# A change to a kernel

A Trainium2 kernel in raw Bass. Each change is traced through the code before it is run; then its result is given, and at the end why.

## The inputs

The reference program's inputs, by name, type and shape:

~~~text
x: float32 [6250, 64]
src: int32 [206250]
dst: int32 [206250]
edge_weight: float32 [206250]
L0_gnn_W1_rel: float32 [64, 64]
L0_gnn_W1_root: float32 [64, 64]
L0_gnn_b1: float32 [64]
L0_gnn_W2_rel: float32 [64, 64]
L0_gnn_W2_root: float32 [64, 64]
L0_gnn_b2: float32 [64]
L1_gnn_Qw0: float32 [64, 64]
L1_gnn_Qb0: float32 [64]
L1_gnn_Ww0: float32 [64, 128]
L1_gnn_Wb0: float32 [64]
L1_gnn_Qw1: float32 [64, 64]
L1_gnn_Qb1: float32 [64]
L1_gnn_Ww1: float32 [64, 128]
L1_gnn_Wb1: float32 [64]
L2_gnn_W1: float32 [64, 64]
L2_gnn_b1: float32 [64]
L2_gnn_W2: float32 [64, 64]
L2_gnn_b2: float32 [64]
L3_gnn_W1: float32 [128, 64]
L3_gnn_b1: float32 [64]
L3_gnn_W2: float32 [64, 64]
L3_gnn_b2: float32 [64]
~~~

## The kernel

This version passes the check below. Parts that the changes do not touch are left out, as marked.

~~~python
import numpy as np
import concourse.bass as bass
from concourse import mybir
from concourse.alu_op_type import AluOpType as ALU
F32, I32, BF16 = mybir.dt.float32, mybir.dt.int32, mybir.dt.bfloat16
ACT = mybir.ActivationFunctionType
AX = mybir.AxisListType
PE_ENGINE, ACT_ENGINE, DVE_ENGINE = (
    mybir.EngineType.PE, mybir.EngineType.Activation, mybir.EngineType.DVE)
P = 128
N_NODES, N_EDGES, D = 6250, 206250, 64
BLOCKS = -(-N_NODES // P)
# ... lines 13 to 40 left out
NWIN = BLOCKS * WPB
WCH = -(-NWIN // P)
PAIRS = WCH * HALVES
CW = BLOCKS + 1
WG, OCT = 4, 16
# ... lines 46 to 51 left out
CHUNK_OCTS = P // OCT
PER_CHUNK, PER_BLOCK = P // WG, WPB // WG
HOTS, PSETS, FETCHES = 4, 3, 3
# ... lines 55 to 57 left out
WRONGS = WCH * P * P - N_EDGES
# ... lines 59 to 90 left out
class Steps:
    def __init__(self, engine, sem):
        self.engine, self.sem, self.n = engine, sem, 0
    def __call__(self, instruction):
        instruction.then_inc(self.sem, 1)
        self.n = self.n + 1
        self.engine.wait_ge(self.sem, self.n)
    def loop(self, begin, end, each, body):
        first = self.n
        with self.engine.Fori(begin, end) as i:
            self.n = first + (i - begin) * each
            body(i)
        self.n = first + (end - begin) * each
def chunk_blocks(c):
    return PER_BANK * (c // 2) + CH * (c % 2), CH if c % 2 == 0 else PER_BANK - CH
def build(nc, x_in, src_in, dst_in, w_in, edges_in, halves_in, firsts_in, coarse_in, mats_in, rows_in, qb_in, e2b_in, out):
    from contextlib import ExitStack
    ctx = ExitStack()
    with ctx:
# ... lines 110 to 113 left out
        sem = sems_of(ctx)
# ... lines 115 to 154 left out
        with scope:
# ... lines 156 to 165 left out
            fetch = sb("fetch", [P, FETCHES, 2, HALVES, 3, CAP], I32)
# ... lines 167 to 171 left out
            nums = sb("nums", [P, 2, 2, P, 2], BF16)
            parts_w = sb("parts_w", [P, 2, P, 3, 2], BF16)
            weight_w = sb("weight_w", [P, 2, P])
            left_w = sb("left_w", [P, P])
# ... lines 176 to 182 left out
            block_most = left_w[:, 0:BLOCKS]
            bad = left_w[:, D:D + 4]
# ... lines 185 to 193 left out
            before = sb("before", [P, P])
# ... lines 195 to 278 left out
        d_loop = kept[:, 14 * P:15 * P]
        d_next = kept[:, 15 * P:16 * P]
        slot_low = kept[:, :].bitcast(BF16).rearrange("p (b n two) -> p b n two", n=BUCKETS, two=2)
        REC_FIELDS_AT, RECS_AT = STREAMS * PIECE_B, ARENA - 6 * RCH * P
        CONV_SUMS_AT = REC_FIELDS_AT + 12 * P
        BACK_SUMS_AT = PIECE_SLOTS * PIECE_B
        NO_USE_AT = CONV_SUMS_AT + 8 * BANK
        rec_fields = halfwords(REC_FIELDS_AT, 6 * P).rearrange("p (a k e) -> p a k e", a=2, k=3)
        recs = halfwords(RECS_AT, 3 * RCH * P).rearrange("p (k t) -> p k t", k=3)
        w_pieces = words(0, W_SLOTS * PIECE * QUAD * P).rearrange("p (a t n) -> p a t n", a=W_SLOTS, t=QUAD)
        SORT_AT = 4 * W_SLOTS * PIECE * QUAD * P
        MARKS_B, R_B, V_B = 2 * TPB * BUCKETS, 2 * TPB * P, 4 * TPB * BUCKETS
        marks = halfwords(SORT_AT, 2 * TPB * BUCKETS).rearrange("p (a m) -> p a m", a=2)
        runs = halfwords(SORT_AT + 2 * MARKS_B, 2 * TPB * BUCKETS).rearrange("p (a m) -> p a m", a=2)
        rank_hot = halfwords(SORT_AT + 4 * MARKS_B, TPB * P).rearrange("p (k n) -> p k n", k=TPB)
        fields = halfwords(SORT_AT + 4 * MARKS_B + R_B, 2 * TPB * BUCKETS)\
            .rearrange("p (k f n) -> p k f n", k=TPB, f=2)
        assert SORT_AT + 4 * MARKS_B + R_B + V_B <= RECS_AT and NO_USE_AT + 2 * BANK <= SORT_AT
        assert BACK_SUMS_AT + 12 * BANK <= RECS_AT
        tail = tab[:, 1, BLOCKS * D + 2 * QUAD * P:].bitcast(BF16)
        beside = pairs_d[:, :, :, :].rearrange("p a b f -> p (a b f)").bitcast(BF16)
        homes = (beside, tail)
        base_of = [t[:, 0:4 * BUCKETS].rearrange("p (a n two) -> p a n two", a=2, two=2) for t in homes]
        pairs_of = [t[:, 200:200 + 12 * TPB].rearrange("p (a k t two) -> p a k t two", a=2, k=3, two=2) for t in homes]
        grid_of = [t[:, 632:632 + 4 * BUCKETS].rearrange("p (a n) -> p a n", a=2) for t in homes]
        turned_of = [t[:, 832:832 + 2 * P].rearrange("p (a n) -> p a n", a=2) for t in homes]
        low_early = beside[:, 1088:1088 + 2 * EARLY_SORTS * BUCKETS].rearrange("p (a n two) -> p a n two", n=BUCKETS, two=2)
        def low_home(i):
            return low_early[:, i] if i < EARLY_SORTS else slot_low[:, SORTED[i], :, :]
        def base_s(i):
            return base_of[i >= EARLY_SORTS][:, i % 2]
        def rec_pairs(i):
            return pairs_of[i >= EARLY_SORTS][:, i % 2]
        def grid_b(i):
            return grid_of[i >= EARLY_SORTS][:, i % 2]
        def grid_t(i):
            return turned_of[i >= EARLY_SORTS][:, i % 2]
        pieces = halfwords(0, PIECE_SLOTS * PIECE * QUAD * P)\
            .rearrange("p (a t n) -> p a t n", a=PIECE_SLOTS, t=QUAD)
        mean_sums = tab[:, 1, BLOCKS * D:BLOCKS * D + 2 * QUAD * P].rearrange("p (a n) -> p a n", a=2)
        conv_sums, back_sums = (words(at, 2 * BANK).rearrange("p (a n) -> p a n", a=2)
                                for at in (CONV_SUMS_AT, BACK_SUMS_AT))
        conv_lows = pairs_d[:, :, :, :].rearrange("p a b f -> p (a b f)")[:, 2 * BANK:3 * BANK]
        back_lows = words(BACK_SUMS_AT + 8 * BANK, BANK)
        no_use = (halfwords(NO_USE_AT, BANK),
                  pairs_d[:, :, :, :].rearrange("p a b f -> p (a b f)").bitcast(BF16)[:, 1408:1408 + BANK])
        first_cells = kept[:, 0:len(COUNTED[0]) * BLOCKS].rearrange("p (g s) -> p g s", s=BLOCKS)
        last_cells = kept[:, 16 * P:16 * P + len(COUNTED[1]) * BLOCKS].rearrange("p (g s) -> p g s", s=BLOCKS)
        fetch_idx = qT[:, :, :].rearrange("p a n -> p (a n)")[:, 0:len(GATHERED) * TPB].bitcast(I32)\
            .rearrange("p (b k) -> p b k", k=TPB)
        fetched3 = tab[:, 0, 0:FETCH_SETS * GT * X3 // 2].bitcast(BF16)\
            .rearrange("p (a t f) -> p a t f", a=FETCH_SETS, t=GT)
        ring_b = halfwords(0, ROWS_AHEAD * GT * 2 * P).rearrange("p (a t f n) -> p a t f n", a=ROWS_AHEAD, f=2, n=P)
        HOT_AT = 2 * ROWS_AHEAD * GT * 2 * P
        tgt_hot = halfwords(HOT_AT, HOT_SETS * GT * P).rearrange("p (a t n) -> p a t n", a=HOT_SETS, n=P)
        H_AT = HOT_AT + 2 * HOT_SETS * GT * P
        h_e = words(H_AT, 2 * BANK).rearrange("p (a n) -> p a n", a=2)
        MSG_AT = H_AT + 8 * BANK
        msg_e = halfwords(MSG_AT, MSG_SETS * GT * X3).rearrange("p (a t k f) -> p a t k f", a=MSG_SETS, t=GT, k=3)
        REST_AT = MSG_AT + 2 * MSG_SETS * GT * X3
        rest_e = words(REST_AT, 2 * BANK).rearrange("p (a n) -> p a n", a=2)
        BIAS_AT, B3_AT = REST_AT + 8 * BANK, ARENA - 2 * BLOCKS * X3
        b2_parts = halfwords(BIAS_AT, BANK)
        b2_left = rest[:, 0, 0:2, :]
        b2_part = rest[:, 0, 2, 0:D // 2].bitcast(BF16)
        b2_mask = rest[:, 0, 3, 0:3]
        tgt3 = halfwords(B3_AT, BLOCKS * X3).rearrange("p (b f) -> p b f", f=X3)
        assert BIAS_AT + 2 * BANK <= B3_AT and BACK_SUMS_AT + 12 * BANK <= BIAS_AT
        acc = ctx.enter_context(nc.psum_tensor("acc", [P, 8 * BANK], F32))
        spare = acc[:, NBANK * BANK:]
        def bank(k):
            return acc[:, k * BANK:(k + 1) * BANK]
        def by_node(t):
            return t.rearrange("p (k n) -> p k n", n=BANK)[:, :, 0:PER_BANK * ACC]\
                .rearrange("p k (j f) -> p k j f", f=ACC)
        sums = by_node(acc[:, 0:NBANK * BANK])
        def mat(name):
            return mats[:, MATS.index(name), :]
        def bias(name, n):
            i = ROWS.index(name)
# ... lines 359 to 364 stand in the diff
        fetched = [sem(f"fetched{s}") for s in range(FETCHES)]
        columns_made, hots_made, group_built, group_laid = (
            sem("columns_made"), sem("hots_made"), sem("group_built"), sem("group_laid"))
        line_stored = [sem(f"line_stored{s}") for s in range(2)]
        block_counted, counts_copied = sem("block_counted"), sem("counts_copied")
        wrongs_summed, wrongs_total, flags_known, build_over = (
            sem("wrongs_summed"), sem("wrongs_total"), sem("flags_known"), sem("build_over"))
        nodes_ready, turned, turned_out = sem("nodes_ready"), sem("turned"), sem("turned_out")
        q_sums, q_biased, q_ready = sem("q_sums"), sem("q_biased"), sem("q_ready")
        dense_sums, dense_out = sem("dense_sums"), sem("dense_out")
        edge_sums, edge_hidden = sem("edge_sums"), sem("edge_hidden")
        msg_sums, msg_ready = sem("msg_sums"), sem("msg_ready")
        root_in, root_out, done, stored = sem("root_in"), sem("root_out"), sem("done"), sem("stored")
        dve_node_step = sem("dve_node_step")
        scope = ExitStack()
        with scope:
            sem = sems_of(scope)
            table_stored = sem("table_stored")
            idx_staged, hot_ready, group_used = sem("idx_staged"), sem("hot_ready"), sem("group_used")
            gathered = [sem(f"gathered{s}") for s in range(SLOTS)]
            low_loaded = [sem(f"low_loaded{s}") for s in range(SLOTS)]
            q_copied, tile_sums, tile_added = sem("q_copied"), sem("tile_sums"), sem("tile_added")
            dve_step, pool_step = sem("dve_step"), sem("pool_step")
            map_made, map_stored, map_loaded = sem("map_made"), sem("map_stored"), sem("map_loaded")
            in_dst, in_edges, g_consts = sem("in_dst"), sem("in_edges"), sem("g_consts")
            recs_cleared, rank_turn, dve_sort_step = sem("recs_cleared"), sem("rank_turn"), sem("dve_sort_step")
            sent = [sem(f"sent{s}") for s in range(SLOTS)]
            padded, pad_stored = sem("padded"), sem("pad_stored")
            counted, base_sums = sem("counted"), sem("base_sums")
            recs_made, recs_staged = sem("recs_made"), sem("recs_staged")
            scattered = [sem(f"scattered{s}") for s in range(SLOTS)]
            slots_loaded, derived = sem("slots_loaded"), sem("derived")
            low_turned, low_copied, low_stored = sem("low_turned"), sem("low_copied"), [
                sem(f"low_stored{s}") for s in range(SLOTS)]
            rows_cleared = sem("rows_cleared")
            rows_loaded = [sem(f"rows_loaded{s}") for s in range(SLOTS)]
            deg_summed, pos2_made = sem("deg_summed"), sem("pos2_made")
        scope = ExitStack()
        with scope:
            sem = sems_of(scope)
            streamed = [sem(f"streamed{s}") for s in range(STREAMS)]
            act_counted, dve_counted = sem("act_counted"), sem("dve_counted")
            lows_laid = sem("lows_laid")
            counts_made, counts_summed = sem("counts_made"), sem("counts_summed")
            w2_cleared, w2_here, b2_here = sem("w2_cleared"), sem("w2_here"), sem("b2_here")
            ends_found, recs_shaped, recs_turned, recs_laid = (
                sem("ends_found"), sem("recs_shaped"), sem("recs_turned"), sem("recs_laid"))
            ends_fetched = [sem(f"ends_fetched{s}") for s in range(2)]
            pairs_made, hot_fields = sem("pairs_made"), sem("hot_fields")
            rows_kept = [sem(f"rows_kept{s}") for s in range(2)]
            fetch_known, low_paired, table3_stored = sem("fetch_known"), sem("low_paired"), sem("table3_stored")
            row_fetched = [sem(f"row_fetched{s}") for s in range(FETCH_SETS)]
            marked, base_summed, base_kept = sem("marked"), sem("base_summed"), sem("base_kept")
            ranked, placed, slots_kept, grid_turned, grid_laid = (
                sem("ranked"), sem("placed"), sem("slots_kept"), sem("grid_turned"), sem("grid_laid"))
            grid_stored = [sem(f"grid_stored{s}") for s in range(2)]
            row_here = [sem(f"row_here{s}") for s in range(ROWS_AHEAD)]
            row_marked, tgt_marked = sem("row_marked"), sem("tgt_marked")
            msg_high, msg_rest, msg_mid = sem("msg_high"), sem("msg_rest"), sem("msg_mid")
            group_summed, edge_block_taken = sem("group_summed"), sem("edge_block_taken")
            b2_ready = sem("b2_ready")
            piece_in = [sem(f"piece_in{s}") for s in range(PIECE_SLOTS)]
            piece_used = sem("piece_used")
            w_here = [sem(f"w_here{s}") for s in range(W_SLOTS)]
            sums_laid, sums_turned, sums_taken = sem("sums_laid"), sem("sums_turned"), sem("sums_taken")
            counts_read = sem("counts_read")
        CONV1, CONV2, MEAN1, MEAN2, TO_SRC, BY_SRC, EDGE = range(7)
        GATHER_NO = {CONV1: 0, CONV2: 1, MEAN1: 2, MEAN2: 3, EDGE: 4}
        STAGE_NO = {CONV1: 0, CONV2: 1, MEAN1: 2, MEAN2: 3, TO_SRC: 4, EDGE: 5}
        ROOT_NO = {CONV2: 0, MEAN1: 4, MEAN2: 7, BY_SRC: 13, EDGE: 20}
        DEGREE_ROOT = 3
        TABLE_OF = {0: 0, 1: 1, 2: 0, 3: 1, 5: 0}
        def irregular(engine, yes=True):
            engine.wait_ge(flags_known, 1)
            k = 0 if yes else 1
            return engine.If(engine.value_load(flags[0:1, k:k + 1], min_val=0, max_val=1) > 0)
        def sync_build(sp):
            sp.dma_start(coarse[:, :], coarse_in.partition_broadcast(P)).then_inc(in_firsts, 16)
            sp.dma_start(x[:, :], x_in).then_inc(in_nodes, 16)
            sp.dma_start(mats[:, :, :], mats_in).then_inc(in_weights, 16)
            sp.dma_start(rows[:, :, :], rows_in.partition_broadcast(P)).then_inc(in_weights, 16)
            with nc.allow_non_contiguous_dma(reason="two numbers for each partition"):
                sp.dma_start(qb[:, :], qb_in).then_inc(in_weights, 16)
            sp.dma_start(bi_stack[0:D, :], mats_in[:, MATS.index("bi1"), :]).then_inc(in_weights, 16)
            sp.dma_start(bi_stack[D:2 * D, :], mats_in[:, MATS.index("bi2"), :]).then_inc(in_weights, 16)
            sp.dma_start(e2[0:D, :], mats_in[:, MATS.index("e2"), :]).then_inc(in_weights, 16)
            sp.dma_start(e2[D:ROW, :], e2b_in).then_inc(in_weights, 16)
            for b in range(BLOCKS):
                sp.wait_ge(group_laid, PER_BLOCK * (b + 1))
                sp.dma_start(a_d[b], a_line[:, b % 2, :]).then_inc(line_stored[b % 2], 16)
                sp.dma_start(w_d[b], w_line[:, b % 2, :]).then_inc(line_stored[b % 2], 16)
            for j in range(2):
                sp.wait_ge(line_stored[j], 32 * -(-(BLOCKS - j) // 2))
            sp.sem_inc(build_over, 1)
        def gpsimd_build(pool):
            def iota(t, pattern, step):
                pool.iota(t, pattern, base=0, channel_multiplier=step,
                          allow_small_or_imprecise_dtypes=True).then_inc(iotas, 1)
            iota(node_no[:, :], [[P, PAIRS]], 1)
            iota(row_iota[:, :], [[1, P]], 0)
            iota(part_iota[:, :], [[1, 1]], 1)
            iota(block_iota[:, :], [[1, BK]], 0)
            iota(tile_iota[:, :], [[P, RCH]], 1)
            def fine_lines(b0, b1, which):
                for b in range(b0, b1):
# ... lines 470 to 481 stand in the diff
                for j in range(2):
                    for h in range(HALVES):
                        b = c * HALVES + h
                        pool.indirect_dma_start(
# ... lines 486 to 491 stand in the diff
        def vector_build(dve):
            v = nc.vector
            step = Steps(dve, build_step)
            def coarse_rows():
                step(v.tensor_tensor(below[:, :, 0:COARSE],
                                     coarse[:, None, :].to_broadcast([P, PAIRS, COARSE]),
                                     node_no[:, :].unsqueeze(2).to_broadcast([P, PAIRS, COARSE]), ALU.is_lt))
                step(v.tensor_reduce(coarse_row[:, :], below[:, :, 0:COARSE], AX.X, ALU.add))
                step(v.tensor_scalar(coarse_row[:, :], coarse_row[:, :], -1.0, 0.0, ALU.add, ALU.max))
                v.tensor_copy(coarse_i[:, :], coarse_row[:, :]).then_inc(coarse_found, 1)
            def fine_rows(b0, b1, which):
                of = slice(b0, b1)
                dve.wait_ge(fine_fetched[which], 16 * (b1 - b0))
                step(v.tensor_tensor(below_fine[:, 0:b1 - b0, :], fine[:, of, :],
                                     node_no[:, of].unsqueeze(2).to_broadcast([P, b1 - b0, FINE]), ALU.is_lt))
                step(v.tensor_reduce(before_first[:, of], below_fine[:, 0:b1 - b0, :], AX.X, ALU.add))
                step(v.scalar_tensor_tensor(before_first[:, of], coarse_row[:, of], float(FINE), before_first[:, of],
                                            ALU.mult, ALU.add))
                v.tensor_scalar(row_of[:, of, 0], before_first[:, of], -1.0, 0.0, ALU.add, ALU.max)
                v.tensor_scalar(row_of[:, of, 1], before_first[:, of], 1.0, None, ALU.max).then_inc(rows_found, 1)
            def shape(c):
                one, two = fetch[:, c % FETCHES, 0], fetch[:, c % FETCHES, 1]
                to = shape_w
                of = node_no[:, c * HALVES:(c + 1) * HALVES].unsqueeze(2).to_broadcast([P, HALVES, CAP])
                dve.wait_ge(fetched[c % FETCHES], 32 * HALVES * (c // FETCHES + 1))
                step(v.tensor_tensor(mask[:, :, :], one[:, :, 1, :], of, ALU.is_equal))
                step(v.copy_predicated(two[:, :, :, :], mask[:, :, :].unsqueeze(2).to_broadcast([P, HALVES, 3, CAP]),
                                       one[:, :, :, :]))
                v.tensor_scalar(bits[:, 0], two[:, :, 0, :], P - 1, None, ALU.bitwise_and)
                v.tensor_scalar(bits[:, 1], two[:, :, 0, :], 7, None, ALU.arith_shift_right)
                if c >= 1:
                    dve.wait_ge(chunk_turned, c)
                v.tensor_copy(to[:, 2], two[:, :, 2, :].bitcast(F32))
                v.tensor_tensor(to[:, 3], two[:, :, 0, :], two[:, :, 1, :], ALU.is_equal)
                step(v.tensor_tensor(own[:, 1], two[:, :, 1, :], of, ALU.not_equal))
                wrong = own[:, 1].unsqueeze(1).to_broadcast([P, 2, HALVES, CAP])
                step(v.scalar_tensor_tensor(own[:, 0:3:2], wrong, 0.0, to[:, 2:4], ALU.is_equal, ALU.mult))
# ... lines 529 to 543 stand in the diff
                return t.rearrange("p a (n two) -> p a n two", two=2)
            def ramp(iota, columns):
                return iota.rearrange("p (n two) -> p n two", two=2).unsqueeze(1)\
                    .to_broadcast([P, OCT, columns // 2, 2])
            def hots(o):
                c, at = o // CHUNK_OCTS, o % CHUNK_OCTS * OCT
                low2, column2 = (nums[:, c % 2, k, at:at + OCT, :] for k in range(2))
                parts = parts_w[:, c % 2, at:at + OCT, :, :].rearrange("p a k two -> p (a k) two")
                at_hot = HOT_OF[o % BLOCK_OCTS]
                over = last_on(HOT_OF, o)
                if over is not None:
                    dve.wait_ge(group_built, (over + 1) * PER_OCT)
                ones_of = hot_c[:, at_hot, 0:OCT, :]
                products = hot_c[:, at_hot, OCT:, :]
                v.tensor_tensor(paired(ones_of), ramp(iota_c[:, :], CW), spread(column2, CW), ALU.is_equal)\
                    .then_inc(columns_made, 1)
# ... lines 560 to 565 stand in the diff
                    .then_inc(hots_made, 1)
            dve.wait_ge(in_firsts, 16)
            dve.wait_ge(iotas, 5)
            coarse_rows()
            v.tensor_copy(iota_s[:, :], row_iota[:, :])
            v.tensor_copy(iota_c[:, :], row_iota[:, 0:CW])
            v.memset(ones[:, :], 1.0)
            v.memset(ones_b[:, :], 1.0)
            v.tensor_scalar(deep[:, :], part_iota[:, :], float(OWN_FROM), None, ALU.is_ge)
            v.tensor_scalar(part_iota1[:, :], part_iota[:, :], 1.0, None, ALU.add)
            v.tensor_scalar(ident[:, :], row_iota[:, :], part_iota[:, :], None, ALU.is_equal)
            step(v.tensor_scalar(ident_b[:, :], row_iota[:, :], part_iota[:, :], None, ALU.is_equal))
            step(v.tensor_tensor(ident2[:, :], ident[:, 0:D], ident[:, D:], ALU.add))
            v.engine_nop().then_inc(consts, 1)
            fine_rows(0, SOON, 0)
            dve.wait_ge(in_weights, 16 * 7)
            v.tensor_tensor(edge_w[:, 0, :], mat("e1a"), mat("e1b"), ALU.subtract)
# ... lines 583 to 589 stand in the diff
                if o in FINE_AT:
# ... lines 591 to 598 stand in the diff
            v.tensor_reduce(totals_w[:, 0:1], sums_w[:, 1, :], AX.X, ALU.add)
            step(v.tensor_scalar(loops, sums_w[:, 2, :], deep[:, :], None, ALU.mult))
            v.engine_nop().then_inc(wrongs_summed, 1)
            dve.wait_ge(counts_copied, BLOCKS)
            both = slice(0, 64)
            diagonal = pair_counts[both, 0:BLOCKS * CW:CW + 1]
            step(v.tensor_reduce(block_most[both, :], pair_counts[both, :].rearrange("p (b n) -> p b n", n=CW),
                                 AX.X, ALU.add))
            step(v.tensor_reduce(bad[both, 1:2], block_most[both, :], AX.X, ALU.max))
            dve.wait_ge(wrongs_total, 1)
            step(v.tensor_tensor(diagonal, diagonal, bank(6)[both, 1:1 + BLOCKS], ALU.subtract))
            v.tensor_reduce(bad[both, 3:4], bank(6)[both, 1:1 + PAIRS], AX.X, ALU.max)
            step(v.tensor_reduce(bad[both, 2:3], pair_counts[both, :], AX.X, ALU.max))
            step(v.tensor_scalar(bad[both, 1:2], bad[both, 1:2], float(REAL * P), None, ALU.is_gt))
            step(v.tensor_tensor(bad[both, 2:3], bad[both, 2:3], bad[both, 3:4], ALU.max))
            step(v.scalar_tensor_tensor(bad[both, 0:1], bad[both, 2:3], float(P), bad[both, 1:2], ALU.is_gt, ALU.max))
            v.engine_nop().then_inc(wrongs_summed, 1)
            dve.wait_ge(wrongs_total, 2)
            step(v.tensor_scalar(wrong_sum[:, 1:2], bank(6)[:, 0:1], float(WRONGS), None, ALU.not_equal))
            step(v.scalar_tensor_tensor(wrong_sum[:, 0:1], bank(6)[:, 64:65], 0.0, wrong_sum[:, 1:2],
                                        ALU.is_gt, ALU.max))
            step(v.tensor_scalar(wrong_sum[:, 1:2], wrong_sum[:, 0:1], 0.0, None, ALU.is_equal))
            v.tensor_copy(flags[:, :], wrong_sum[:, :]).then_inc(flags_known, 1)
        def scalar_build(act):
            def lay(c):
                act.wait_ge(chunk_turned, c + 1)
                if c >= 2:
                    act.wait_ge(hots_made, (c - 1) * CHUNK_OCTS)
                of = bank(6)[:, 0:3 * P].rearrange("p (k e) -> p k e", k=3)
                nc.scalar.copy(nums[:, c % 2, 0:2, :, :], of[:, 0:2, :].unsqueeze(3).to_broadcast([P, 2, P, 2]))
                nc.scalar.copy(weight_w[:, c % 2, :], of[:, 2, :]).then_inc(chunk_laid, 1)
            lay(0)
            for g in range(GROUPS_W):
                b, i = divmod(g, PER_BLOCK)
                if i == 0 and b >= 2:
                    act.wait_ge(line_stored[b % 2], 32 * (b // 2))
                act.wait_ge(group_built, g + 1)
                at_set = SET_OF[i]
                of = acc[:, at_set * 2 * BANK:(at_set + 1) * 2 * BANK]\
                    .rearrange("p (h n) -> p h n", n=BANK)[:, :, 0:WG * 2 * CW]\
                    .rearrange("p h (t m k) -> p h m k t", t=WG, m=2)
                for m, line in enumerate((a_line, w_line)):
                    to = line[:, b % 2, :].rearrange("p (k h n) -> p h k n", n=WPB, h=HALVES)
                    ins = nc.scalar.copy(to[:, :, :, i * WG:(i + 1) * WG], of[:, :, m, 0:BLOCKS, :])
                ins.then_inc(group_laid, 1)
                c, k = divmod(g, PER_CHUNK)
                if k == 16 and c + 1 < WCH:
                    lay(c + 1)
                if i == PER_OCT * (BLOCK_OCTS - 1):
                    act.wait_ge(block_counted, b + 1)
                    nc.scalar.copy(pair_counts[0:32, b * CW:(b + 1) * CW], bank(7)[0:32, 0:CW]).then_inc(counts_copied, 1)
        def tensor_build(pe):
            mm = nc.tensor.matmul
            def turn(c):
                pe.wait_ge(chunk_shaped, c + 1)
                if not isinstance(c, int) or c >= 1:
                    pe.wait_ge(chunk_laid, c)
                for h in range(HALVES):
                    rows_of, nodes = slice(h * CAP, (h + 1) * CAP), slice(h * WPB, (h + 1) * WPB)
                    for k in range(3):
                        for j in range(HALVES):
                            at = k * P + j * WPB
                            last = mm(bank(6)[rows_of, at:at + WPB], shape_w[:, k, j, :], ident[:, nodes],
                                      start=True, stop=True)
                last.then_inc(chunk_turned, 1)
            def count_pairs(b, o):
                if o == 0 and (not isinstance(b, int) or b >= 1):
                    pe.wait_ge(counts_copied, b)
                for k in range(OCT):
                    last = mm(bank(7)[0:32, 0:CW], ones_b[:, 0:32], hot_c[:, HOT_OF[o], k, :], start=o == 0 and k == 0,
                              stop=True, skip_group_check=True)
                if o == BLOCK_OCTS - 1:
                    last.then_inc(block_counted, 1)
            def build_block(b):
                first = isinstance(b, int) and b == 0
                for g in range(BLOCK_GROUPS):
                    o = g // PER_OCT
                    if g % PER_OCT == 0:
                        pe.wait_ge(hots_made, b * BLOCK_OCTS + o + 1)
                        count_pairs(b, o)
# ... lines 679 to 697 left out
            with pe.Fori(1, WCH - 1) as c:
# ... lines 699 to 701 left out
            with pe.Fori(0, 2) as h:
                build_block(h + (2 * WCH - 3))
# ... lines 704 to 708 left out
        def root(dve, n):
            nc.vector.engine_nop().then_inc(root_in, 1)
# ... lines 711 to 719 left out
        def layer_norm(dve, node, n, part, h, own=False):
# ... lines 721 to 726 left out
            node(v.tensor_tensor(of_part(part, x[:, :]), of_part(part, x[:, :]), wide_stat(part, 0),
                                 ALU.subtract))
# ... lines 729 to 742 left out
        def block_tiles(step, totals, total, total_i, first_tile):
# ... lines 744 to 749 left out
            step(v.tensor_tensor(first_tile[:, :], first_tile[:, :], total[:, :], ALU.subtract))
# ... lines 751 to 934 left out
        def edge_norms(dve, node, n):
            v = nc.vector
            for j, part in enumerate(PARTS):
# ... lines 938 to 944 left out
                if j >= 1:
                    v.engine_nop().then_inc(done, 1)
# ... lines 947 to 1142 left out
        def vector_general(dve):
            v = nc.vector
            step = Steps(dve, dve_step)
            node = Steps(dve, dve_node_step)
# ... lines 1147 to 1188 left out
            def bases(n):
                v.engine_nop().then_inc(counted, 1)
# ... lines 1191 to 1223 left out
            sort_step = Steps(dve, dve_sort_step)
# ... lines 1225 to 1305 left out
            def ready():
                v.engine_nop().then_inc(nodes_ready, 1)
# ... lines 1308 to 1342 left out
            def number_slots():
                step(slot_numbers(step, TILES))
                v.engine_nop().then_inc(pos2_made, 1)
# ... lines 1346 to 1828 left out
        def vector_dense(dve):
            v = nc.vector
            node = Steps(dve, dve_node_step)
            def table_chunk(layer, c):
# ... lines 1833 to 1837 left out
                if layer in (0, 1, 4):
# ... lines 1839 to 1846 left out
                    node(v.tensor_tensor(left_over, of, high, ALU.subtract))
                    node(v.tensor_copy(mid, left_over))
                    node(v.tensor_tensor(lowest, left_over, mid, ALU.subtract))
                elif layer == 5:
# ... lines 1851 to 1855 left out
                    node(v.tensor_tensor(left_over, left, src[0], ALU.subtract))
                    v.tensor_copy(src[1], left_over)
                    node(v.tensor_copy(tgt[0], of))
                    node(v.tensor_tensor(src[2], left_over, src[1], ALU.subtract))
                    node(v.tensor_tensor(left_over, of, tgt[0], ALU.subtract))
                    node(v.tensor_copy(tgt[1], left_over))
                    v.tensor_tensor(tgt[2], left_over, tgt[1], ALU.subtract).then_inc(dense_out, 1)
# ... lines 1863 to 1897 left out
            def part_norms(p, k):
# ... lines 1899 to 1921 left out
                v.engine_nop().then_inc(nodes_ready, 1)
# ... lines 1923 to 2010 left out
            def fetch_rows():
# ... lines 2012 to 2022 left out
                v.engine_nop().then_inc(fetch_known, 1)
# ... lines 2024 to 2046 left out
            v.engine_nop().then_inc(counts_made, 1)
# ... lines 2048 to 2057 left out
            v.engine_nop().then_inc(counts_read, 1)
# ... lines 2059 to 2107 left out
            def bias_parts():
# ... lines 2109 to 2114 left out
                node(v.tensor_tensor(left, b2_rows[:, :], part, ALU.subtract))
                for k in (1, 2):
                    node(v.tensor_copy(part, left))
                    node(v.scalar_tensor_tensor(chosen, part, b2_mask[0:3, k:k + 1], chosen, ALU.mult, ALU.add))
                    node(v.tensor_tensor(left, left, part, ALU.subtract))
# ... lines 2120 to 2148 left out
            def rests(m):
# ... lines 2150 to 2153 left out
                v.scalar_tensor_tensor(rest_e[:, m % 2, 0:nt * D].rearrange("p (t f) -> p t f", t=nt),
                                       bank(2 + m % 2)[:, 0:nt * D].rearrange("p (t f) -> p t f", t=nt), 0.0,
                                       msg_e[:, m % MSG_SETS, 0:nt, 0, :], ALU.max, ALU.subtract)\
                    .then_inc(msg_rest, 1)
            def lowest_parts(m):
                nt = group_tiles(m)
                dve.wait_ge(msg_mid, m + 1)
                v.tensor_tensor(msg_e[:, m % MSG_SETS, 0:nt, 2, :],
                                rest_e[:, m % 2, 0:nt * D].rearrange("p (t f) -> p t f", t=nt),
                                msg_e[:, m % MSG_SETS, 0:nt, 1, :], ALU.subtract).then_inc(msg_ready, 1)
# ... lines 2164 to 2168 left out
            def edge_variance(k):
# ... lines 2170 to 2180 left out
                node(v.tensor_tensor(of_part(part, x[:, :]), of_part(part, x[:, :]), wide_stat(part, 0), ALU.subtract))
# ... lines 2182 to 2184 left out
                v.engine_nop().then_inc(root_in, 1)
            def edge_norm(k):
# ... lines 2187 to 2191 left out
                v.engine_nop().then_inc(done, 1)
# ... lines 2193 to 2540 left out
~~~

## The check

Each version is built for the chip and then run in the instruction-level simulator with its race detector on. The run must end, and the outputs must be finite and agree with the reference within bounds. A version can fail by a data race, a semaphore race, a deadlock, NaN or inf, wrong values, a read of memory that it has not written, or a refusal by the build. The simulator fills memory that was never written with NaN and refuses most reads of bytes that still belong to an earlier tile.

## Change 1, to the kernel above

~~~diff
--- before.py
+++ after.py
@@ -359,6 +359,7 @@
             return rows[:, i:i + 1, :].to_broadcast([P, n, D])
         in_firsts, in_nodes, in_weights = sem("in_firsts"), sem("in_nodes"), sem("in_weights")
         coarse_found, fine_fetched = sem("coarse_found"), [sem(f"fine_fetched{s}") for s in range(5)]
+        part_step, parts_split = sem("part_step"), sem("parts_split")
         iotas, consts, build_step = sem("iotas"), sem("consts"), sem("build_step")
         rows_found, chunk_shaped, chunk_turned, chunk_laid = (
             sem("rows_found"), sem("chunk_shaped"), sem("chunk_turned"), sem("chunk_laid"))
@@ -470,12 +471,28 @@
                     pool.indirect_dma_start(
                         fine[:, b, :], None, firsts_in,
                         bass.IndirectOffsetOnAxis(coarse_i[:, b:b + 1], 0)).then_inc(fine_fetched[which], 16)
+            g = nc.gpsimd
+            part = Steps(pool, part_step)
+            def split(c):
+                w = weight_w[:, c % 2, :]
+                parts = [parts_w[:, c % 2, :, k, :] for k in range(3)]
+                pool.wait_ge(chunk_laid, c + 1)
+                if c >= 2:
+                    pool.wait_ge(hots_made, (c - 1) * CHUNK_OCTS)
+                part(g.tensor_copy(parts[0], w.unsqueeze(2).to_broadcast([P, P, 2])))
+                part(g.tensor_tensor(left_w[:, :], w, parts[0][:, :, 0], ALU.subtract))
+                part(g.tensor_copy(parts[1], left_w[:, :].unsqueeze(2).to_broadcast([P, P, 2])))
+                part(g.tensor_tensor(left_w[:, :], left_w[:, :], parts[1][:, :, 0], ALU.subtract))
+                part(g.tensor_copy(parts[2], left_w[:, :].unsqueeze(2).to_broadcast([P, P, 2])))
+                pool.engine_nop().then_inc(parts_split, 1)
             pool.wait_ge(coarse_found, 1)
             fine_lines(0, SOON, 0)
             for c in range(WCH):
                 if c == SOON // HALVES:
                     for which in range(1, len(FINE_ROWS) - 1):
                         fine_lines(FINE_ROWS[which], FINE_ROWS[which + 1], which)
+                if c >= FETCHES:
+                    split(c - FETCHES)
                 pool.wait_ge(rows_found, sum(HALVES * (c + 1) > first for first in FINE_ROWS[:-1]))
                 if c >= FETCHES:
                     pool.wait_ge(chunk_turned, c - FETCHES + 1)
@@ -486,6 +503,8 @@
                             fetch[:, c % FETCHES, j, h, :, :].rearrange("p k e -> p (k e)"), None, halves_in,
                             bass.IndirectOffsetOnAxis(row_of[:, b, j:j + 1], 0)
                         ).then_inc(fetched[c % FETCHES], 16)
+            for c in range(WCH - FETCHES, WCH):
+                split(c)
         def last_on(order, n):
             at = order[n % len(order)]
             return max((m for m in range(max(0, n - len(order)), n) if order[m % len(order)] == at), default=None)
@@ -529,15 +548,6 @@
                 v.tensor_reduce(sums_w[:, :, c * HALVES:(c + 1) * HALVES], own[:, :, :, :], AX.X, ALU.add)
                 v.scalar_tensor_tensor(to[:, 0:2], wrong, PAD_LOW, bits[:, :], ALU.mult, ALU.max)\
                     .then_inc(chunk_shaped, 1)
-            def split(c):
-                w = weight_w[:, c % 2, :]
-                parts = [parts_w[:, c % 2, :, k, :] for k in range(3)]
-                dve.wait_ge(chunk_laid, c + 1)
-                step(v.tensor_copy(parts[0], w.unsqueeze(2).to_broadcast([P, P, 2])))
-                step(v.tensor_tensor(left_w[:, :], w, parts[0][:, :, 0], ALU.subtract))
-                step(v.tensor_copy(parts[1], left_w[:, :].unsqueeze(2).to_broadcast([P, P, 2])))
-                step(v.tensor_tensor(left_w[:, :], left_w[:, :], parts[1][:, :, 0], ALU.subtract))
-                step(v.tensor_copy(parts[2], left_w[:, :].unsqueeze(2).to_broadcast([P, P, 2])))
             def spread(number, columns):
                 return number.unsqueeze(2).to_broadcast([P, OCT, columns // 2, 2])
             def paired(t):
@@ -560,6 +570,8 @@
                 v.tensor_tensor(paired(hot_s[:, at_hot, :, :]), ramp(iota_s[:, :], P), spread(low2, P),
                                 ALU.is_equal)
                 dve.wait_ge(columns_made, o + 1)
+                if o % CHUNK_OCTS == 0:
+                    dve.wait_ge(parts_split, c + 1)
                 v.tensor_tensor(products.rearrange("p (a k) n -> p a k n", k=3),
                                 ones_of.unsqueeze(2).to_broadcast([P, OCT, 3, CW]),
                                 parts.unsqueeze(2).to_broadcast([P, 3 * OCT, CW // 2, 2]), ALU.mult)\
@@ -583,7 +595,6 @@
             step(v.tensor_copy(edge_w[:, 1, :], mat("e1b")))
             step(v.memset(pair_counts, 0.0))
             shape(0)
-            split(0)
             for o in range(OCTS):
                 c, k = divmod(o, CHUNK_OCTS)
                 hots(o)
@@ -591,8 +602,6 @@
                     fine_rows(FINE_ROWS[FINE_AT[o]], FINE_ROWS[FINE_AT[o] + 1], FINE_AT[o])
                 if k == 1 and c + 1 < WCH:
                     shape(c + 1)
-                if k == 6 and c + 1 < WCH:
-                    split(c + 1)
             v.memset(bad[:, :], 0.0)
             v.tensor_copy(wsums[:, :], sums_w[:, 0, :])
             v.tensor_copy(wrongs[:, :], sums_w[:, 1, :])
~~~

### Trace

1. The hunks, in order.
- Names: adds semaphores `part_step` and `parts_split`.
- `gpsimd_build`: adds `g`, `part = Steps(pool, part_step)` and `split(c)`. It waits `chunk_laid` and, from c = 2, `hots_made`. It reads `weight_w[:, c % 2]`, writes `parts_w[:, c % 2]`, and writes and reads `left_w`. It increments `parts_split`.
- Fetch loop: calls `split(c - FETCHES)` from c = 3, ahead of the `rows_found` and `chunk_turned` waits. After the loop it runs the last three splits.
- `vector_build`: deletes `split`, and with it `dve.wait_ge(chunk_laid, c + 1)`.
- `hots`: adds `dve.wait_ge(parts_split, c + 1)` at the first octet of a chunk, before the product.
- Vector order: removes the calls `split(0)` and, at k == 6, `split(c + 1)`.

2. Constants. `P // OCT` = 8 octets per chunk. `turn` lays two halves of `WPB` columns in a P-wide field, so `WPB` = 64. `BLOCKS` = 49, `NWIN` = 3136, `WCH` = 25. The pool loop splits 0 at c = 3 and 21 at c = 24, then 22, 23 and 24 follow. That makes 25 increments of `parts_split`. DVE waits for 1 up to 25 as c runs 0 to 24, so the count closes.

3. Are the Pool operands legal? `weight_w` and `left_w` come from `sb` with the default dtype, and `parts_w` is BF16, also from `sb`. None is PSUM, which the Trainium skill's GPSIMD reference forbids to that engine. The ops are `tensor_copy` and `tensor_tensor` subtract, at shapes [128,128,2] and [128,128]. The two inputs of the subtract are `w` at [P, P] and `parts[0][:, :, 0]` at [P, P]. The shapes agree.

4. Is the chain inside `split` ordered? `Steps.__call__` does `then_inc` and then `wait_ge` after each of the five operations. The GPSIMD reference warns that consecutive Pool instructions are no barrier between cores, and a completion wait stands between each pair here. `pool.engine_nop().then_inc(parts_split, 1)` comes after the wait on the last copy, so its increment is behind landed data.

5. Can `parts_w` or `left_w` be overwritten while in use? split(2) writes `parts_w[:, 0]`, which hots(0) to hots(7) read. It waits `hots_made` >= (2 - 1) * 8 = 8, the increments of those eight products. A middle case, split(12), waits 88, which is octets 0 to 87, so chunk 10 is done. `left_w` also carries `bad` and `block_most`, which DVE writes after the octet loop. DVE has by then waited `parts_split` >= 25, so Pool is finished with it. This closes.

6. Can ACT overwrite `weight_w` under Pool? lay(2) writes `weight_w[:, 0]` after `act.wait_ge(hots_made, 8)`. `hots_made` cannot reach 1 until the product of octet 0, which stands behind `parts_split` >= 1, hence behind split(0). In general lay(c) needs octet 8(c - 2), which is behind split(c - 2). This closes through DVE.

7. Can the new queue order block? split(0) precedes fetch(3) and needs `chunk_laid` 1, which depends on fetch(0), shape(0), turn(0) and lay(0), all earlier. split(10) needs `chunk_laid` 11 and `hots_made` 72, also earlier than fetch(13)'s consumers. There is one tighter tie: hots(8c) now needs split(c), which sits behind fetch(c + 2) and its `rows_found` wait. For the later chunks that wait must be met by `fine_rows` run at octets in `FINE_AT`. The values of `FINE_AT`, `FINE_ROWS` and `SOON` are left out, so this tie remains undecided.

8. The removed wait is `dve.wait_ge(chunk_laid, c + 1)`. What else did it guard? ACT in `lay(c)` writes two things before that increment:
`nc.scalar.copy(nums[:, c % 2, 0:2, :, :], ...)`
`nc.scalar.copy(weight_w[:, c % 2, :], of[:, 2, :]).then_inc(chunk_laid, 1)`
The split used only `weight_w`, but `hots` reads `nums`: `low2, column2 = (nums[:, c % 2, k, at:at + OCT, :] for k in range(2))`. Does `hots` have a wait of its own for them?

9. Trip o = 0, c = 0, at = 0. After the change DVE runs `shape(0)`, whose last instruction increments `chunk_shaped`, and goes straight into `hots(0)`. `over = last_on(HOT_OF, 0)`: the range is from max(0, negative) = 0 to 0, empty, so `over` is None and there is no wait. The next instruction is
`v.tensor_tensor(paired(ones_of), ramp(iota_c[:, :], CW), spread(column2, CW), ALU.is_equal)`
It reads `nums[:, 0, 1, 0:16, :]`.
The second, into `hot_s`, reads `nums[:, 0, 0, 0:16, :]`. Only after these come `dve.wait_ge(columns_made, 1)` and the new `dve.wait_ge(parts_split, 1)`.

10. Who writes those bytes at that time? The writer is lay(0) on ACT, after `chunk_turned` 1. That needs the twelve matmuls of turn(0), which need `chunk_shaped` 1 from the instruction immediately ahead on DVE. DVE has nothing to wait for, so its read comes while PE has not yet turned. Could an earlier DVE wait imply `chunk_laid` 1? Before hots(0) the waits are `in_firsts`, `iotas`, `fine_fetched`, `in_weights`, `fetched` and the step waits of DVE itself. None depends on lay(0), which comes after shape(0). In the other direction lay(0) waits `chunk_turned` only, with no wait on hots. ACT's write and DVE's read are unordered both ways.

11. Does the later `parts_split` wait help? It orders the product and octets 1 to 7 of the chunk, since split(c) waited `chunk_laid` c + 1. It does not cover the two comparisons of octet 8c itself.

12. Middle trip, o = 80, c = 10. Known DVE waits before it: shape(10) waited `chunk_turned` 10, which is turn(9), and shape(11) comes only at k = 1 of chunk 10. `parts_split` stood at 10, which implies `chunk_laid` 10, not 11. The `group_built` wait concerns an older octet. PE's placement of turn(10) is left out, but a PE wait on `chunk_laid` is for c = 10 only. No printed line gives `chunk_laid` 11 before octet 80's comparisons.

13. What would the values do? The bytes read at o = 0 are not yet written with the node numbers. If NaN, `is_equal` yields 0 or 1 rather than NaN, so the fault need not appear as NaN. The product would use wrong one-hots, giving wrong counts. The race detector, however, sees DVE's read and ACT's write of `nums[:, 0]` with nothing between them, and that is earlier than any output comparison.

14. Weighing. Operand legality, the Pool chain, reuse of `parts_w`, `left_w` and `weight_w`, and semaphore counts all close. A block through `FINE_AT` stays open but would lie later than octet 0. The certain fault is the lost `chunk_laid` wait: the comparisons of the first octet of a chunk read `nums` unordered with `lay`, at o = 0 on every schedule. An uninitialised-read report is a second way the same fault could be named. The forecast is a data race on `nums` between the Vector and Scalar engines.

Verdict before the run: it fails with a data race (chance of passing: 4 in 100).

### Result

The version read memory that it had not written, or went out of bounds.

~~~text
RuntimeError: Attempt to read data for sbuf tensor nums (id: 47) accessed memory that's uninitialized
~~~

## Trying a fix

Steps 8 to 10 found this fault: the uninitialized `nums` (id 47) in the message matches the comparisons in `hots(0)`, exposed when DVE's `chunk_laid` wait left with `split`. That wait must return at each chunk's first octet, ahead of both comparisons.

~~~diff
--- before.py
+++ after.py
@@ -566,4 +566,6 @@
                 ones_of = hot_c[:, at_hot, 0:OCT, :]
                 products = hot_c[:, at_hot, OCT:, :]
+                if o % CHUNK_OCTS == 0:
+                    dve.wait_ge(chunk_laid, c + 1)
                 v.tensor_tensor(paired(ones_of), ramp(iota_c[:, :], CW), spread(column2, CW), ALU.is_equal)\
                     .then_inc(columns_made, 1)
~~~

The wait puts the `nums` copy of `lay(c)` ahead of the comparisons; octets 1 to 7 follow in DVE order. `chunk_laid` reaches 25, the last count needed, and `lay(c)` depends only on octets before 8c. The open risk is the older tie from `parts_split` through fetch(c + 2) to `rows_found`, since `FINE_AT` is left out: a deadlock could have been hidden. A pass is likelier. Chance of passing: 85 in 100.

The patched version passed the check.

The pass confirms the cause, and the tie through `FINE_AT` did not block; the patched version was not run on a chip. The patch cures the fault and keeps `split` on Pool; it gives up only the comparisons' freedom to start before `lay(c)`. "That wait must return" is too strong: moving the `parts_split` wait ahead of the comparisons would also imply `chunk_laid`, but would add more order.

## Why change 1 failed

The rule comes from the code and the check: a read of what another engine wrote needs a wait that implies the write. Before the change, `split(0)` ahead of `hots(0)` and `split(c + 1)` at `k == 6` gave that wait to the comparisons too. A chip can meet this fault too: the Trainium skill's architecture overview calls unsynchronised access to one memory a real hazard. Stale numbers would give wrong one-hot columns (not run).

The trace in hindsight. Steps 8 to 12 reached the cause. The wrong choice is in steps 13 and 14. Step 13 says "The bytes read at o = 0 are not yet written", yet sets the race detector only against the output comparison and leaves out the memory check, and step 14 demotes the uninitialised read to a second name for the fault. Nothing printed supports that ranking.

The printed code points the other way. Step 10 itself says that DVE has nothing to wait for while PE has yet to turn, so the read was likely to come before any write, and the check lists such a read as a failure of its own. Step 13's remark on `is_equal` and NaN is beside the point, since the read itself is refused.

The block left open in step 7 did not occur: the patched version keeps the Pool order of change 1 and passed.

To carry over. When a block moves to another engine, take each wait that leaves the old queue and list every later read or write there that relied on it, including those of buffers the block never touched. If the first unguarded read is likely to precede the buffer's first write, expect an uninitialised read to be reported rather than a race.
